# A change to a kernel

A Trainium2 kernel in raw Bass. Each change is traced through the code before it is run; then its result is given, and at the end why.

## The inputs

From the reference program:

~~~python
kernel_name = 'mk_decoder_preln_d2_seqx_r8_95ce6c'
~~~

The reference program's inputs, by name, type and shape:

~~~text
x: float32 [64, 128, 128]
ctx_512: float32 [64, 77, 64]
L0_attn_Wqkv: float32 [128, 384]
L0_attn_bqkv: float32 [384]
L0_attn_Wout: float32 [128, 128]
L0_attn_bout: float32 [128]
L0_attn_omega: float32 [2, 16, 8, 32]
L0_attn_quad_nodes: float32 [2]
L0_attn_quad_weights: float32 [2]
L0_xattn_Wq: float32 [128, 1024]
L0_xattn_Wk: float32 [64, 1024]
L0_xattn_Wv: float32 [64, 1024]
L0_xattn_Wo: float32 [1024, 128]
L0_xattn_bo: float32 [128]
L0_ffn_wqkv: float32 [2, 128, 1536]
L0_ffn_q_scale: float32 [2, 64]
L0_ffn_k_scale: float32 [2, 64]
L0_ffn_wo: float32 [2, 512, 128]
L0_ffn_ln_g: float32 [2, 128]
L0_ffn_ln_b: float32 [2, 128]
L0_ffn_w1: float32 [2, 128, 682]
L0_ffn_b1: float32 [2, 682]
L0_ffn_w2: float32 [2, 341, 128]
L0_ffn_b2: float32 [2, 128]
L1_attn_norm_weight: float32 [128]
L1_attn_fwd_W_in: float32 [772, 128]
L1_attn_fwd_conv_w: float32 [512, 4]
L1_attn_fwd_conv_b: float32 [512]
L1_attn_fwd_dt_bias: float32 [4]
L1_attn_fwd_A_log: float32 [4]
L1_attn_fwd_D: float32 [4]
L1_attn_fwd_norm_w: float32 [256]
L1_attn_fwd_W_out: float32 [128, 256]
L1_attn_bwd_W_in: float32 [772, 128]
L1_attn_bwd_conv_w: float32 [512, 4]
L1_attn_bwd_conv_b: float32 [512]
L1_attn_bwd_dt_bias: float32 [4]
L1_attn_bwd_A_log: float32 [4]
L1_attn_bwd_D: float32 [4]
L1_attn_bwd_norm_w: float32 [256]
L1_attn_bwd_W_out: float32 [128, 256]
L1_attn_proj_W: float32 [128, 256]
L1_attn_proj_b: float32 [128]
L1_xattn_Wq: float32 [128, 128]
L1_xattn_bq: float32 [128]
L1_xattn_Wk: float32 [64, 128]
L1_xattn_bk: float32 [128]
L1_xattn_Wv: float32 [64, 128]
L1_xattn_bv: float32 [128]
L1_xattn_Wo: float32 [128, 128]
L1_xattn_bo: float32 [128]
L1_ffn_W1: float32 [16, 128, 64]
L1_ffn_b1: float32 [16, 64]
L1_ffn_W2: float32 [16, 64, 128]
L1_ffn_b2: float32 [16, 128]
L1_ffn_Wr: float32 [128, 16]
L1_ffn_br: float32 [16]
~~~

## The kernel

This version passes the check below. Parts that the changes do not touch are left out, as marked.

~~~python
import itertools
from contextlib import ExitStack
import numpy as np
import concourse.bass as bass
from concourse import mybir
F32 = mybir.dt.float32
ALU = mybir.AluOpType
ACT = mybir.ActivationFunctionType
AX = mybir.AxisListType.X
T = 128
C = 128
LN_EPS = 1e-5
# ... lines 13 to 15 left out
        lanes = [(0, 1)] if len(sems) == 1 else [(0,), (1,)]
# ... lines 17 to 21 left out
        for sem in self.sems:
            eng.sem_inc(sem, self.per_trip)
    def did(self, name, lane):
        n = lane % len(self.sems)
        order = self.orders[n]
        assert order[self.next[n]] == (name, lane), (order[self.next[n]], name, lane)
        self.next[n] = (self.next[n] + 1) % self.per_trip
        return self.sems[n], 1
    def at(self, name, trip, lane, ago=0):
        n = lane % len(self.sems)
        place = self.orders[n].index((name, lane)) + 1
        return self.sems[n], trip * self.per_trip + (self.per_trip * (1 - ago) + place)
class Batch:
    def __init__(self, base, trip=None, turn=2):
        self.base, self.trip, self.turn, self.lane, self.slot = base, trip, turn, base % 2, base % 4
# ... lines 37 to 39 left out
    def loaded(self, k=16):
        fixed = self.base // 2 * k + k
        return fixed if self.trip is None else self.trip * (self.turn // 2 * k) + fixed
# ... lines 43 to 49 left out
    def index(self):
        return self.base if self.trip is None else self.trip * self.turn + self.base
class Stage:
    def __init__(self, sem, names, reach=2):
        self.sem, self.names, self.next, self.reach = sem, names.split(), 0, reach
    def start(self, eng):
        eng.sem_inc(self.sem, self.reach * len(self.names))
    def did(self, name):
        assert self.names[self.next] == name, (self.names[self.next], name)
        self.next = (self.next + 1) % len(self.names)
        return self.sem, 1
    def at(self, name, b, ago=0):
        per = len(self.names)
        return self.sem, b.times(per, (self.reach - ago) * per + self.names.index(name) + 1)
def pipeline(eng, count, depth, step, turn=2):
    first = -(-depth // turn) * turn
    first += (count - first) % turn
    for n in range(first):
        step(lambda lag: Batch(n - lag) if n >= lag else None)
    with eng.Fori(0, (count - first) // turn) as trip:
        for n in range(first, first + turn):
            step(lambda lag: Batch(n - lag, trip, turn))
    for n in range(count, count + depth):
        step(lambda lag: Batch(n - lag) if n - lag < count else None)
class Memory:
# ... lines 75 to 82 left out
    def sb(self, name, shape):
        return self.stack.enter_context(self.nc.sbuf_tensor(f"{self.prefix}_{name}", shape, F32, side=self.side))
    def weights(self, name, key):
        buf = self.sb(name, [128, sum(width for _, width in PACKED[key])])
# ... lines 87 to 91 left out
    def ps(self, name, shape):
        return self.stack.enter_context(self.nc.psum_tensor(f"{self.prefix}_{name}", shape, F32))
    def sem(self, name):
        self.sems.append(self.nc.alloc_semaphore(f"{self.prefix}_{name}"))
        return self.sems[-1]
    def lanes(self, name):
        return [self.sem(f"{name}{lane}") for lane in (0, 1)]
def flat(ap):
    return ap.rearrange("p b c -> p (b c)")
def row_bc(dram, n=128):
    return dram.partition_broadcast(n)
def diagonal(buf, blocks, step, width, rows=128):
    whole = buf[:]
    return bass.AP(tensor=whole.tensor, offset=whole.offset,
                   ap=[[whole.ap[0][0], rows], [step, blocks], [1, width]])
def constants(nc, g, block_scope):
    m = Memory(nc, block_scope, "k")
    g.ident = m.sb("ident", [128, 128])
    g.tri = m.sb("tri", [128, 128])
# ... lines 111 to 113 left out
def make_constants(pool, g, made):
    for buf, value in ((g.ident, 0.0), (g.tri, 1.0), (g.ones, 1.0), (g.local, 0.0)):
        pool.memset(buf[:], value).then_inc(made, 1)
    pool.wait_ge(made, 4)
    pool.affine_select(out=g.ident[:], in_=g.ident[:], compare_op=ALU.not_equal, fill=1.0,
                       base=0, pattern=[[-1, 128]], channel_multiplier=1).then_inc(made, 1)
    pool.affine_select(out=g.tri[:], in_=g.tri[:], compare_op=ALU.is_ge, fill=0.0,
                       base=0, pattern=[[1, 128]], channel_multiplier=-1).then_inc(made, 1)
    pool.affine_select(out=g.local[:], in_=g.local[:], compare_op=ALU.is_ge, fill=-1e30,
                       base=0, pattern=[[-1, 128]], channel_multiplier=1).then_inc(made, 1)
    pool.wait_ge(made, 7)
    pool.affine_select(out=g.local[:], in_=g.local[:], compare_op=ALU.is_ge, fill=-1e30,
                       base=64, pattern=[[1, 128]], channel_multiplier=-1).then_inc(made, 1)
def both(m, name, shape):
    return [m.sb(f"{name}{lane}", shape) for lane in (0, 1)]
def row_statistics(v, vec, trip, l, stats, mv, carrier, src):
    v.bn_stats(stats, src).then_inc(*vec.did("stats", l))
    v.wait_ge(*vec.at("stats", trip, l))
    v.memset(carrier, 0.0)
    v.bn_aggr(mv[:], stats).then_inc(*vec.did("mv", l))
def rsqrt_of_variance(sc, act, trip, l, rstd, mv, eps, ln="lnv", exp="rstd"):
    sc.activation(rstd[:, 0:1], mv[:, 1:2], ACT.Ln, bias=eps[:]).then_inc(*act.did(ln, l))
    sc.wait_ge(*act.at(ln, trip, l))
# ... lines 137 to 144 stand in the diff
        w, part = m.weights("w", "linear")
        wqkv, bqkv, wout, bout = (part[n] for n in ("wqkv", "bqkv", "wout", "bout"))
        omega = part["omega"].rearrange("p (q a r m) -> p q a r m", q=HALVES, a=2, r=R)
# ... lines 148 to 204 stand in the diff
                sp.dma_start(w[:], d["p_linear"]).then_inc(loaded, 16)
                def step(at):
# ... lines 207 to 216 stand in the diff
                sp.dma_start(g.cross_bo[:], row_bc(d["L0_xattn_bo"])).then_inc(g.fetched, 16)
            @block.gpsimd
            def _(gp):
# ... lines 220 to 236 stand in the diff
                        l = b.lane
                        qk = qkv[l][:, 0:2 * C].rearrange("p (h e) -> p h e", e=HD)
                        gp.wait_ge(*act_key.at("rn", b))
# ... lines 240 to 271 stand in the diff
                sc.activation(freq, freq, ACT.Sqrt).then_inc(prep, 1)
# ... lines 273 to 281 stand in the diff
                        l = b.lane
                        sc.wait_ge(*vec_qkv.at("ssm", b))
                        sc.activation(ss[l][:, 1], ss[l][:, 0], ACT.Ln, scale=2.0 ** 20).then_inc(*act_key.did("lnn"))
                        sc.wait_ge(*act_key.at("lnn", b))
                        sc.activation(ss[l][:, 2], ss[l][:, 1], ACT.Exp, scale=-0.5, bias=lnscale[:]
                                      ).then_inc(*act_key.did("rn"))
                    b = at(FEAT)
                    if b:
                        sc.wait_ge(*pe_feat.at("f", b))
                        sc.wait_ge(*pe_score1.at("s1", b, ago=2))
# ... lines 292 to 302 stand in the diff
                        sc.wait_ge(*vec_norm.at("mv", b))
# ... lines 304 to 337 stand in the diff
                            for a in (0, 1):
                                rows = slice(64 * a, 64 * a + 64)
# ... lines 340 to 355 stand in the diff
                                mm = te.matmul(feat[:, i, 2 * T * half:2 * T * half + 2 * T],
                                               omega[rows, half].rearrange("p a r m -> p (a r m)"),
                                               two(qkT[b.lane][rows]), start=True, stop=True)
                        mm.then_inc(*pe_feat.did("f"))
                    b = at(SCORE)
                    if b:
# ... lines 362 to 440 stand in the diff
                                       op1=ALU.subtract).then_inc(prep, 1)
                hi, lo = float(np.exp(np.float64(20.0))), float(np.exp(np.float64(-20.0)))
                v.tensor_scalar(high[:], fweight[:, 1:2], hi, None, ALU.mult)
                v.tensor_scalar(low[:], fweight[:, 1:2], lo, None, ALU.mult)
                scale = freq.unsqueeze(2).to_broadcast([C, R, M])
                for q in range(HALVES):
# ... lines 447 to 465 stand in the diff
                        v.wait_ge(x_in[l], b.loaded())
                        v.bn_stats(stats[l][:], xin[l][:]).then_inc(*vec_norm.did("stats"))
# ... lines 468 to 512 stand in the diff
                        v.wait_ge(*act_qkv.at("sq", b))
                        v.tensor_reduce(ss[l][:, 0], sq[l][:].rearrange("p (h e) -> p h e", e=HD), AX, ALU.add
# ... lines 515 to 521 stand in the diff
    HB = 6
    d = g.d
    with ExitStack() as stack:
        m = Memory(nc, stack, "ca")
        wqk, wvo, bo = g.wqk, g.wvo, g.cross_bo
        eps = m.sb("eps", [128, 1])
        stats, mv, rstd = both(m, "stats", [T, 6]), both(m, "mv", [T, 2]), both(m, "rstd", [T, 2])
        xn, xnT = both(m, "xn", [T, C]), both(m, "xnT", [C, T])
        ctx = both(m, "ctx", [S, CD])
        ctxT = both(m, "ctxT", [2 * CD, S])
        gT = both(m, "gT", [2 * CD, PAIRS, T])
        prob = [m.sb(f"prob{i}", [T, H, S]) for i in range(4)]
        mx, sm = both(m, "mx", [T, H]), both(m, "sm", [T, 2, H])
        probT = [m.sb(f"probT{l}", [S, 2, 2, 4, T]) for l in (0, 1)]
        oT = both(m, "oT", [2 * CD, PAIRS, T])
# ... lines 537 to 540 left out
        zeroed = m.sem("zeroed")
        t_in, c_in = m.lanes("t_in"), m.lanes("c_in")
        vec_norm = Stage(m.sem("vec_norm"), "stats mv xn")
        vec_soft = Stage(m.sem("vec_soft"), "max0 max1 sub0 sub1")
        vec_sum = Stage(m.sem("vec_sum"), "sum rsum")
        vec_out = Stage(m.sem("vec_out"), "x")
        act_norm = Stage(m.sem("act_norm"), "lnv rstd")
        act_turn = Stage(m.sem("act_turn"), "xnT")
        act_key = Stage(m.sem("act_key"), "gT")
        act_soft = Stage(m.sem("act_soft"), "exp")
        act_prob = Stage(m.sem("act_prob"), "pT0 pT1")
        act_out = Stage(m.sem("act_out"), "oT")
        pe_turn = Stage(m.sem("pe_turn"), "xnT")
        pe_key = Stage(m.sem("pe_key"), "g odd s")
        pe_prob = Stage(m.sem("pe_prob"), "pT0 pT1")
        pe_out = Stage(m.sem("pe_out"), "o y")
        pool_norm = Stage(m.sem("pool_norm"), "xb")
        pool_prob = Stage(m.sem("pool_prob"), "norm")
        NORM, TURN, KEY, SOFT, SUMS, PROB, OUT = range(7)
        NZERO = 1
        one = lambda b: flat(g.x[:, bass.ds(b.index, 1), :])
# ... lines 562 to 566 left out
        with nc.Block() as block:
            @block.sync
            def _(sp):
                sp.wait_ge(zeroed, NZERO)
                def step(at):
                    b = at(TURN)
                    if b:
                        index = b.index if b.trip is None else sp.snap(b.index)
                        src = d["ctx_T"][bass.ds(index, 1)].rearrange("b c s -> (b c) s")
# ... lines 576 to 579 left out
                    if b:
                        index = b.index if b.trip is None else sp.snap(b.index)
                        src = d["ctx_512"][bass.ds(index, 1)].rearrange("b s c -> (b s) c")
# ... lines 583 to 605 left out
                        gp.tensor_tensor(one(b), one(b), bo[:], ALU.add).then_inc(*pool_norm.did("xb"))
# ... lines 607 to 653 left out
            def _(te):
# ... lines 655 to 662 left out
                def step(at):
# ... lines 664 to 710 left out
                    if b:
# ... lines 712 to 715 left out
                        for i in range(PAIRS):
                            for a, j in ((0, i), (1, (i + HB) % PAIRS)):
                                rows, q = slice(CD * a, CD * a + CD), place(a, j)
# ... lines 719 to 727 left out
            def _(v):
# ... lines 729 to 731 left out
                def step(at):
                    b = at(SOFT)
                    if b:
                        l = b.lane
                        two = lambda ap: ap[:, 0:2 * HB].rearrange("p (a h) -> p a h", a=2)
# ... lines 737 to 776 left out
ROT_DIM = 64
def shape_tables():
    window, half = 64, np.arange(0, ROT_DIM, 2, dtype=np.float32)
# ... lines 780 to 788 left out
PACKED = {
# ... lines 790 to 798 left out
    "experts": (("w1", 1024), ("w2", 1024), ("b2", 128), ("wr", 16), ("b1", 1024), ("br", 16)),
}
def packed(key, parts):
    buf = np.zeros((128, sum(width for _, width in PACKED[key])), np.float32)
    start = 0
    for name, width in PACKED[key]:
        part = np.asarray(parts[name])
        part = np.broadcast_to(part, (128, width)) if part.ndim == 1 else part.reshape(part.shape[0], width)
        buf[:part.shape[0], start:start + width] = part
        start += width
    return buf
def laid_out(inputs):
# ... lines 811 to 817 stand in the diff
        omega[h, :, h // 2 % 2, h % 2] = d["L0_attn_omega"][:, h].swapaxes(0, 1)
    by_node = np.arange(128) // 32 % 2
    arrays["p_linear"] = packed("linear", {
        "wqkv": d["L0_attn_Wqkv"], "bqkv": d["L0_attn_bqkv"], "wout": d["L0_attn_Wout"], "bout": d["L0_attn_bout"],
        "omega": omega.reshape(heads * dim, -1), "node": column(d["L0_attn_quad_nodes"][by_node]),
        "fweight": column(d["L0_attn_quad_weights"][by_node]), "freq": d["L0_attn_quad_nodes"]})
    arrays["p_cross"] = packed("cross", {
        "wqT": chunks(d["L0_xattn_Wq"].T), "wkT": chunks(d["L0_xattn_Wk"].T), "wvT": chunks(d["L0_xattn_Wv"].T),
        "wo": chunks(d["L0_xattn_Wo"])})
    local, gated = [], []
    for layer in (0, 1):
        scales = [d[f"L0_ffn_{side}_scale"][layer] for side in "qk"]
        swapped = [np.roll(s, ROT_DIM // 2) for s in scales]
# ... lines 831 to 845 left out
    rows = lambda parts: np.stack(parts, axis=1)
# ... lines 847 to 866 left out
def local_attention(nc, g, layer):
    H, HD = 8, ROT_DIM
    PAIRS, INNER, HALF = H // 2, H * HD, C // 2
    d = g.d
    first = layer == 0
    with ExitStack() as stack:
        m = Memory(nc, stack, f"l{layer}")
        w, part = g.local_w[layer]
        wqkv = part["wqkv"].rearrange("p (a n) -> p a n", a=3)
# ... lines 876 to 884 left out
        sq, rc, rs = (both(m, n, [T, 2, H, HD]) for n in ("sq", "rc", "rs"))
# ... lines 886 to 890 left out
        mx, sm = both(m, "mx", [T, 2, PAIRS]), both(m, "sm", [T, 2, H])
        attT = both(m, "attT", [2 * HD, PAIRS, T])
# ... lines 893 to 896 left out
        zeroed, prep = m.sem("zeroed"), m.sem("prep")
# ... lines 898 to 907 left out
        act_turn = Stage(m.sem("act_turn"), "qT kT")
        act_exp = Stage(m.sem("act_exp"), "exp")
        act_att = Stage(m.sem("act_att"), "pT0 pT1 oT")
        pe_hT = Stage(m.sem("pe_hT"), "hT")
        pe_qk = Stage(m.sem("pe_qk"), "qk")
        pe_score = Stage(m.sem("pe_score"), "qT kT v s")
        pe_att = Stage(m.sem("pe_att"), "pT0 pT1 pv ao")
        pool_sum = Stage(m.sem("pool_sum"), "rot")
        pool_norm = Stage(m.sem("pool_norm"), "norm")
        pool_prob = Stage(m.sem("pool_prob"), "norm")
        pool_in = Stage(m.sem("pool_in"), "c0 y0")
        LOAD, READY, TURN, QKV, SCORE, SOFT, SUMS, ATT, OUT = range(9)
        NZERO = 10
        one = lambda ap, b: flat(ap[:, bass.ds(b.index, 1), :])
# ... lines 922 to 1177 left out
def gated_mlp(nc, g, layer):
# ... lines 1179 to 1181 left out
    Q, N = 4, 2 * T
    d = g.d
    last = layer == 1
    with ExitStack() as stack:
# ... lines 1186 to 1193 left out
        stats, mv = both(m, "stats", [T, Q, 6]), both(m, "mv", [T, Q, 2])
        lnv, rstd = both(m, "lnv", [T, Q]), both(m, "rstd", [T, Q])
        off, hin = both(m, "off", [T, Q, C]), both(m, "hin", [T, Q, C])
# ... lines 1197 to 1200 left out
        zeroed, h_in = m.sem("zeroed"), g.quad_in[layer]
# ... lines 1202 to 1206 left out
        vec_out = [Stage(m.sem(f"vec_out{half}"), "x") for half in (0, 1)]
# ... lines 1208 to 1211 left out
        pe_out = [Stage(m.sem(f"pe_out{half}"), "o") for half in (0, 1)]
        pool_norm = Stage(m.sem("pool_norm"), "c n", reach=4)
        pool_res = Stage(m.sem("pool_res"), "yb yx" if last else "yb")
        STAT, NORM, TURN, GATE, OUT = range(5)
        NZERO = 5
        residual = g.x if last else g.y
        quad = lambda ap, b: ap[:, bass.ds(b.index * Q, Q), :]
        one = lambda ap, b, i: flat(ap[:, bass.ds(b.index * Q + i, 1), :])
# ... lines 1220 to 1385 left out
    low = g.y[:, bass.ds(index * 4, 4), 0:C // 2]
    high = g.y[0:T - 1, bass.ds(index * 4, 4), C // 2:C]
# ... lines 1388 to 1398 left out
def prepare(nc, g):
    H, HD, CD = 16, 64, 64
    PAIRS = H // 2
    DIRS, TAPS, NH, DS = 2, 4, 4, 128
    DI, HEADS, HALVES = NH * HD, DIRS * NH, 2
# ... lines 1404 to 1493 left out
def mamba(nc, g):
    DIRS, TAPS, NH, HD, DS = 2, 4, 4, 64, 128
    DI = NH * HD
# ... lines 1497 to 1509 left out
        wx, wbc, wz, wdt, wout = g.wx, g.wbc, g.wz, g.wdt, g.wout
# ... lines 1511 to 1517 left out
        r, xn = both(m, "r", [T, C]), both(m, "xn", [T, C])
        stats, mv, rstd = both(m, "stats", [T, 6]), both(m, "mv", [T, 2]), both(m, "rstd", [T, 3])
        rms = both(m, "rms", [T, 3])
        xT = both(m, "xT", [C, PAD + T + PAD])
# ... lines 1522 to 1539 left out
        zeroed = m.sem("zeroed")
        series = " ".join(f"p{n}" for n in range(TERMS, 0, -1))
        vec_norm = Stage(m.sem("vec_norm"), "stats mv r xn")
# ... lines 1543 to 1547 left out
        vec_out = Stage(m.sem("vec_out"), "u acc x")
        act_norm = Stage(m.sem("act_norm"), "lnv rstd rvar lnq rms")
        act_turn = Stage(m.sem("act_turn"), "xT")
# ... lines 1551 to 1553 left out
        act_out = Stage(m.sem("act_out"), "usq lns rs")
# ... lines 1555 to 1557 left out
        pe_out = Stage(m.sem("pe_out"), "out")
        pool_norm = Stage(m.sem("pool_norm"), "xp xr")
# ... lines 1560 to 1562 left out
        NORM, TURN, PROJ, SEG, OUT = range(5)
        ORDER = [*SHIFTED, *[c for c in ((0, 0), (0, 1), (1, 0), (1, 1)) if c not in SHIFTED]]
        SILU = f"sb{NSH - 1}"
        one = lambda b: flat(g.x[:, bass.ds(b.index, 1), :])
        two = lambda ap: ap.rearrange("p a c -> p (a c)")
# ... lines 1568 to 1816 left out
                    v.tensor_scalar(xn[l][:], r[l][:], rms[l][:, 2:3], None, ALU.mult).then_inc(*vec_norm.did("xn"))
# ... lines 1818 to 1824 left out
                    v.tensor_scalar(row(3), row(2), 2.0, None, ALU.add).then_inc(*vec_dt.did("den"))
# ... lines 1826 to 1907 left out
                        v.tensor_tensor(two(xs[l][:]), x_ps[:], two(cbx), ALU.add).then_inc(*vec_x.did("xb"))
# ... lines 1909 to 1920 left out
    H, HD, CD, S = 16, 8, g.d["ctx_512"].shape[2], g.d["ctx_512"].shape[1]
    GROUPS = 4
    SLOT, WIDE = 16, 48
# ... lines 1924 to 1932 left out
        stats, mv, rstd = both(m, "stats", [T, 6]), both(m, "mv", [T, 2]), both(m, "rstd", [T, 2])
        xn, xnT, qT = both(m, "xn", [T, C]), both(m, "xnT", [C, T]), both(m, "qT", [C, T])
        ctxT, kT = both(m, "ctxT", [CD, S]), both(m, "kT", [C, S])
        kblock = both(m, "kblock", [C, 4, S])
        vpad = [m.sb(f"vpad{i}", [128, H // 2, 2 * WIDE]) for i in range(4)]
        prob = [m.sb(f"prob{i}", [T, H, S]) for i in range(4)]
        probT = both(m, "probT", [128, H, T])
        mx, rden = both(m, "mx", [T, H]), both(m, "rden", [T, H])
        oT = both(m, "oT", [128, 2, T])
        att, attT = both(m, "att", [T, C]), both(m, "attT", [C, T])
# ... lines 1943 to 1946 left out
        zeroed, prep, scaled, made = (m.sem(n) for n in ("zeroed", "prep", "scaled", "made"))
        c_in = m.lanes("c_in")
        vec_norm = Stage(m.sem("vec_norm"), "stats mv xn")
        vec_key = Stage(m.sem("vec_key"), "v")
        vec_soft = Stage(m.sem("vec_soft"), "max sub")
        vec_out = Stage(m.sem("vec_out"), "rden att attT x")
        act_norm = Stage(m.sem("act_norm"), "lnv rstd")
        act_turn = Stage(m.sem("act_turn"), "xnT")
        act_key = Stage(m.sem("act_key"), "qT kT")
        act_soft = Stage(m.sem("act_soft"), "exp")
        act_prob = Stage(m.sem("act_prob"), "pT0 pT1")
        act_out = Stage(m.sem("act_out"), "oT")
        pe_turn = Stage(m.sem("pe_turn"), "xnT")
        pe_key = Stage(m.sem("pe_key"), "qkv s")
        pe_prob = Stage(m.sem("pe_prob"), "pT0 pT1", reach=4)
        pe_out = Stage(m.sem("pe_out"), "pv pvT attT y")
        pool_norm = Stage(m.sem("pool_norm"), "xb")
        pool_key = Stage(m.sem("pool_key"), "kb")
        NORM, TURN, KEY, SOFT, PROB, OUT = 0, 1, 2, 3, 5, 6
        NZERO = 6
        by_head = lambda ap: ap.rearrange("p j (k e) -> p j k e", k=2)
        one = lambda b: flat(g.x[:, bass.ds(b.index, 1), :])
# ... lines 1969 to 2008 left out
                        gp.tensor_tensor(one(b), one(b), bo, ALU.add).then_inc(*pool_norm.did("xb"))
# ... lines 2010 to 2207 left out
                        v.tensor_copy(attT[b.lane][:], out_ps[:, 0:T]).then_inc(*vec_out.did("attT"))
# ... lines 2209 to 2222 left out
        xn, xnT = both(m, "xn", [T, C]), both(m, "xnT", [C, T])
        stats, mv, rstd = both(m, "stats", [T, 6]), both(m, "mv", [T, 2]), both(m, "rstd", [T, 2])
# ... lines 2225 to 2236 left out
        zeroed = m.sem("zeroed")
        vec_norm = Stage(m.sem("vec_norm"), "stats mv xn")
        vec_route = Stage(m.sem("vec_route"), "logit top chosen left mask plus gate")
        vec_hid = Stage(m.sem("vec_hid"), "hb")
        vec_out = Stage(m.sem("vec_out"), "x")
        act_norm = Stage(m.sem("act_norm"), "lnv rstd")
        act_turn = Stage(m.sem("act_turn"), "xnT")
        act_out = Stage(m.sem("act_out"), "gT hT0 hT1")
# ... lines 2245 to 2469 left out
~~~

## The check

Each version is built for the chip and then run in the instruction-level simulator with its race detector on. The run must end, and the outputs must be finite and agree with the reference within bounds. A version can fail by a data race, a semaphore race, a deadlock, NaN or inf, wrong values, a read of memory that it has not written, or a refusal by the build. The simulator fills memory that was never written with NaN and refuses most reads of bytes that still belong to an earlier tile.

## Change 1, to the kernel above

~~~diff
--- before.py
+++ after.py
@@ -137,8 +137,8 @@
     sc.activation(rstd[:, 1:2], rstd[:, 0:1], ACT.Exp, scale=-0.5).then_inc(*act.did(exp, l))
 def linear_attention(nc, g):
     H, HD, M, R = 16, 8, 32, 2
-    GROUPS, HALVES = 4, 2
-    SLOT, WIDE = 16, 48
+    GROUPS, HALVES, QUADS = 4, 2, 4
+    WINDOW, APART = 32, 40
     d = g.d
     with ExitStack() as stack:
         m = Memory(nc, stack, "la")
@@ -148,57 +148,50 @@
         freq, node = part["freq"], part["node"]
         fweight = m.sb("fweight", [128, 2])
         fbias, low, high = m.sb("fbias", [128, 2]), m.sb("low", [128, 1]), m.sb("high", [128, 1])
-        xin, xn = both(m, "xin", [T, C]), both(m, "xn", [T, C])
-        off = both(m, "off", [T, C])
+        centre, wcentred = m.sb("centre", [C, C]), m.sb("wcentred", [C, 3 * C])
+        xin, xT = both(m, "xin", [T, C]), both(m, "xT", [C, T])
         stats, mv, rstd = both(m, "stats", [T, 6]), both(m, "mv", [T, 2]), both(m, "rstd", [T, 2])
-        xnT = both(m, "xnT", [C, T])
         qkv, sq = both(m, "qkv", [T, 3 * C]), both(m, "sq", [T, 2 * C])
         ss = both(m, "ss", [T, 3, 2 * H])
         eps, lnscale = m.sb("eps", [128, 1]), m.sb("lnscale", [128, 1])
         qkT = both(m, "qkT", [C, 2, T])
         ef = both(m, "ef", [128, GROUPS, HALVES, 2, T])
         sm = both(m, "sm", [T, 2, 2, 2, HALVES, T])
-        vpad = [m.sb(f"vpad{i}", [T, H // 2, 2 * WIDE]) for i in range(4)]
-        oT = both(m, "oT", [128, 2, T])
-        rden = both(m, "rden", [T, 2, H])
-        att, attT = both(m, "att", [T, C]), both(m, "attT", [C, T])
+        vpad = [m.sb(f"vpad{i}", [T, QUADS, 4 * APART]) for i in range(4)]
+        onepad = m.sb("onepad", [T, 4 * APART])
+        rden, attT = both(m, "rden", [C, 2, T]), both(m, "attT", [C, T])
         feat = m.ps("feat", [128, GROUPS, 512])
         score = m.ps("score", [128, 2, 4, T])
         front = m.ps("front", [128, 512])
         turned = m.ps("turned", [128, 4, T])
-        loaded, zeroed, prep, made = (m.sem(n) for n in ("loaded", "zeroed", "prep", "made"))
-        x_in = m.lanes("x_in")
+        loaded, zeroed, prep, made, centred = (m.sem(n) for n in ("loaded", "zeroed", "prep", "made", "centred"))
+        x_in, xT_in = m.lanes("x_in"), m.lanes("xT_in")
         vec_norm = Stage(m.sem("vec_norm"), "stats mv")
         vec_qkv = Stage(m.sem("vec_qkv"), "qkv ss ssm")
+        vec_mask = Stage(m.sem("vec_mask"), "m0")
         vec_mask1 = Stage(m.sem("vec_mask1"), "m1")
-        vec_feat = Stage(m.sem("vec_feat"), "clip0")
-        pool_feat = Stage(m.sem("pool_feat"), "clip1")
-        vec_mask = Stage(m.sem("vec_mask"), "m0")
         vec_out = Stage(m.sem("vec_out"), "den rden att")
         vec_last = Stage(m.sem("vec_last"), "x")
         act_norm = Stage(m.sem("act_norm"), "lnv rstd")
-        act_turn = Stage(m.sem("act_turn"), "xnT")
         act_qkv = Stage(m.sem("act_qkv"), "sq")
         act_key = Stage(m.sem("act_key"), "lnn rn")
         act_keyT = Stage(m.sem("act_keyT"), "qkT")
         act_feat = Stage(m.sem("act_feat"), "e0 e1")
-        act_out = Stage(m.sem("act_out"), "oT")
-        act_att = Stage(m.sem("act_att"), "attT")
         pe_feat = Stage(m.sem("pe_feat"), "f")
         pe_score = Stage(m.sem("pe_score"), "s0")
         pe_score1 = Stage(m.sem("pe_score1"), "s1")
-        pe_out = Stage(m.sem("pe_out"), "pv pvT attT", reach=4)
+        pe_out = Stage(m.sem("pe_out"), "pv", reach=4)
         pe_qkv = Stage(m.sem("pe_qkv"), "qkv")
         pe_last = Stage(m.sem("pe_last"), "y")
         pe_key = Stage(m.sem("pe_key"), "qkT")
-        pe_norm = Stage(m.sem("pe_norm"), "xnT")
-        pool_norm = Stage(m.sem("pool_norm"), "c xn xb")
+        pool_norm = Stage(m.sem("pool_norm"), "xb")
         pool_key = Stage(m.sem("pool_key"), "qkn v")
-        NORM, QKV, KEY, FEAT, SCORE, OUT, LAST = range(7)
-        NLOAD, NZERO, NMADE = 16, 6, 8
+        pool_feat = Stage(m.sem("pool_feat"), "clip0 clip1")
+        NORM, QKV, KEY, FEAT, SCORE, OUT = range(6)
+        NLOAD, NZERO, NMADE = 16, 7, 8
         two = lambda ap: ap.rearrange("p a c -> p (a c)")
-        by_head = lambda buf: buf[:].rearrange("p j (k e) -> p j k e", k=2)
         many = lambda ap: ap.rearrange("p i h a t -> p (i h a t)")
+        apart = lambda buf: buf[:].rearrange("p j (k w) -> p j k w", w=APART)
         with nc.Block() as block:
             @block.sync
             def _(sp):
@@ -207,10 +200,13 @@
                     b = at(NORM)
                     if b:
                         index = b.index if b.trip is None else sp.snap(b.index)
-                        src = d["x"][bass.ds(index, 1)].rearrange("b t c -> (b t) c")
+                        rows = d["x"][bass.ds(index, 1)].rearrange("b t c -> (b t) c")
+                        turned_rows = d["x_T"][bass.ds(index, 1)].rearrange("b c t -> (b c) t")
                         sp.wait_ge(*pool_norm.at("xb", b, ago=2))
-                        sp.dma_start(xin[b.lane][:], src).then_inc(x_in[b.lane], 16)
-                pipeline(sp, g.NB, LAST + 2, step, turn=4)
+                        sp.dma_start(xin[b.lane][:], rows).then_inc(x_in[b.lane], 16)
+                        sp.wait_ge(*pe_qkv.at("qkv", b, ago=2))
+                        sp.dma_start(xT[b.lane][:], turned_rows).then_inc(xT_in[b.lane], 16)
+                pipeline(sp, g.NB, OUT + 1, step, turn=4)
                 sp.dma_start(g.cross_w[:], d["p_cross"]).then_inc(g.fetched, 16)
                 sp.dma_start(g.state_w[:], d["p_state"]).then_inc(g.fetched, 16)
                 sp.dma_start(g.steps_w[:], d["p_steps"]).then_inc(g.fetched, 16)
@@ -220,17 +216,16 @@
                 make_constants(gp, g, made)
                 for i in range(4):
                     gp.memset(vpad[i][:], 0.0).then_inc(zeroed, 1)
+                gp.memset(onepad[:], 0.0).then_inc(zeroed, 1)
                 gp.memset(eps[:], LN_EPS).then_inc(zeroed, 1)
                 gp.memset(lnscale[:], 10.0 * float(np.log(2.0))).then_inc(zeroed, 1)
                 gp.wait_ge(zeroed, NZERO)
-                for i in range(4):
-                    gp.memset(by_head(vpad[i])[:, :, :, HD:HD + 1], 1.0).then_inc(zeroed, 1)
+                gp.memset(onepad[:].rearrange("p (k w) -> p k w", w=APART)[:, :, 0:HD], 1.0).then_inc(zeroed, 1)
                 for stage in (pool_norm, pool_key, pool_feat):
                     stage.start(gp)
                 gp.wait_ge(loaded, NLOAD)
-                gp.wait_ge(prep, 8)
                 gp.wait_ge(made, NMADE)
-                gp.wait_ge(zeroed, NZERO + 4)
+                gp.wait_ge(zeroed, NZERO + 1)
                 def step(at):
                     b = at(KEY)
                     if b:
@@ -240,32 +235,24 @@
                         gp.tensor_tensor(qk, qk, ss[l][:, 2].unsqueeze(2).to_broadcast([T, 2 * H, HD]), ALU.mult
                                          ).then_inc(*pool_key.did("qkn"))
                         gp.wait_ge(*pe_out.at("pv", b, ago=4))
-                        split = lambda ap: ap.rearrange("p (j k e) -> p j k e", k=2, e=HD)
-                        gp.tensor_tensor(by_head(vpad[b.slot])[:, :, :, 0:HD], split(qkv[l][:, 2 * C:3 * C]),
+                        split = lambda ap: ap.rearrange("p (j k e) -> p j k e", k=4, e=HD)
+                        gp.tensor_tensor(apart(vpad[b.slot])[:, :, :, 0:HD], split(qkv[l][:, 2 * C:3 * C]),
                                          split(g.ones[:]), ALU.mult
                                          ).then_inc(*pool_key.did("v"))
+                    b = at(FEAT)
+                    if b:
+                        for u in (0, 1):
+                            f = many(ef[b.lane][:, 2 * u:2 * u + 2])
+                            gp.wait_ge(*act_feat.at(f"e{u}", b))
+                            gp.wait_ge(made, NMADE)
+                            gp.tensor_scalar(f, f, high[:, 0:1], low[:, 0:1], ALU.min, ALU.max
+                                             ).then_inc(*pool_feat.did(f"clip{u}"))
                     b = at(NORM)
                     if b:
-                        l = b.lane
-                        gp.wait_ge(*act_norm.at("rstd", b))
-                        gp.tensor_tensor(off[l][:], xin[l][:], mv[l][:, 0:1].to_broadcast([T, C]), ALU.subtract
-                                         ).then_inc(*pool_norm.did("c"))
-                        gp.wait_ge(*pool_norm.at("c", b))
-                        gp.wait_ge(*pe_norm.at("xnT", b, ago=2))
-                        gp.tensor_tensor(xn[l][:], off[l][:], rstd[l][:, 1:2].to_broadcast([T, C]), ALU.mult
-                                         ).then_inc(*pool_norm.did("xn"))
-                        if at(FEAT):
-                            gp.wait_ge(*act_feat.at("e1", at(FEAT)))
-                        gp.tensor_tensor(flat(g.x[:, bass.ds(b.index, 1), :]), xin[l][:], bout, ALU.add
+                        gp.wait_ge(x_in[b.lane], b.loaded())
+                        gp.tensor_tensor(flat(g.x[:, bass.ds(b.index, 1), :]), xin[b.lane][:], bout, ALU.add
                                          ).then_inc(*pool_norm.did("xb"))
-                    elif at(FEAT):
-                        gp.wait_ge(*act_feat.at("e1", at(FEAT)))
-                    b = at(FEAT)
-                    if b:
-                        f = many(ef[b.lane][:, 2:4])
-                        gp.tensor_scalar(f, f, high[:, 0:1], low[:, 0:1], ALU.min, ALU.max
-                                         ).then_inc(*pool_feat.did("clip1"))
-                pipeline(gp, g.NB, LAST + 2, step, turn=4)
+                pipeline(gp, g.NB, OUT + 1, step, turn=4)
             @block.scalar
             def _(sc):
                 sc.wait_ge(prep, 3)
@@ -273,9 +260,10 @@
                 sc.activation(fweight[:, 1:2], fweight[:, 0:1], ACT.Sqrt).then_inc(prep, 1)
                 sc.preload_act_table_set("natural_log_exp_and_others")
                 sc.activation(fbias[:, 1:2], fbias[:, 0:1], ACT.Ln).then_inc(prep, 1)
-                for stage in (act_norm, act_turn, act_qkv, act_key, act_keyT, act_feat, act_out, act_att):
+                for stage in (act_norm, act_qkv, act_key, act_keyT, act_feat):
                     stage.start(sc)
                 sc.wait_ge(prep, 8)
+                sc.wait_ge(zeroed, NZERO + 1)
                 def step(at):
                     b = at(KEY)
                     if b:
@@ -292,11 +280,15 @@
                         for u in (0, 1):
                             sc.activation(many(ef[b.lane][:, 2 * u:2 * u + 2]), two(feat[:, 2 * u:2 * u + 2]), ACT.Exp,
                                           bias=fbias[:, 0:1]).then_inc(*act_feat.did(f"e{u}"))
-                    b = at(OUT)
-                    if b:
-                        sc.wait_ge(*pe_out.at("pv", b))
-                        sc.wait_ge(*pe_out.at("pvT", b, ago=2))
-                        sc.activation(two(oT[b.lane][:]), feat[:, 0, 0:2 * T], ACT.Copy).then_inc(*act_out.did("oT"))
+                    b = at(KEY)
+                    if b:
+                        sc.wait_ge(*pe_key.at("qkT", b))
+                        sc.wait_ge(*pe_feat.at("f", b, ago=2))
+                        sc.activation(two(qkT[b.lane][:]), two(turned[:, 0:2]), ACT.Copy).then_inc(*act_keyT.did("qkT"))
+                    b = at(QKV)
+                    if b:
+                        sc.wait_ge(*vec_qkv.at("qkv", b))
+                        sc.activation(sq[b.lane][:], qkv[b.lane][:, 0:2 * C], ACT.Square).then_inc(*act_qkv.did("sq"))
                     b = at(NORM)
                     if b:
                         l = b.lane
@@ -304,34 +296,18 @@
                         sc.activation(rstd[l][:, 0:1], mv[l][:, 1:2], ACT.Ln, bias=eps[:]).then_inc(*act_norm.did("lnv"))
                         sc.wait_ge(*act_norm.at("lnv", b))
                         sc.activation(rstd[l][:, 1:2], rstd[l][:, 0:1], ACT.Exp, scale=-0.5).then_inc(*act_norm.did("rstd"))
-                    b = at(QKV)
-                    if b:
-                        sc.wait_ge(*vec_qkv.at("qkv", b))
-                        sc.activation(sq[b.lane][:], qkv[b.lane][:, 0:2 * C], ACT.Square).then_inc(*act_qkv.did("sq"))
-                    b = at(KEY)
-                    if b:
-                        sc.wait_ge(*pe_key.at("qkT", b))
-                        sc.wait_ge(*pe_feat.at("f", b, ago=2))
-                        sc.activation(two(qkT[b.lane][:]), two(turned[:, 0:2]), ACT.Copy).then_inc(*act_keyT.did("qkT"))
-                    b = at(OUT)
-                    if b:
-                        sc.wait_ge(*pe_out.at("attT", b))
-                        sc.wait_ge(*pe_last.at("y", b, ago=2))
-                        sc.activation(attT[b.lane][:], turned[:, 2], ACT.Copy).then_inc(*act_att.did("attT"))
-                    b = at(NORM)
-                    if b:
-                        sc.wait_ge(*pe_norm.at("xnT", b))
-                        sc.wait_ge(*pe_qkv.at("qkv", b, ago=2))
-                        sc.activation(xnT[b.lane][:], front[:, 3 * C:4 * C], ACT.Copy).then_inc(*act_turn.did("xnT"))
-                pipeline(sc, g.NB, LAST + 2, step, turn=4)
+                pipeline(sc, g.NB, OUT + 1, step, turn=4)
             @block.tensor
             def _(te):
-                for stage in (pe_feat, pe_score, pe_score1, pe_out, pe_qkv, pe_last, pe_key, pe_norm):
+                for stage in (pe_feat, pe_score, pe_score1, pe_out, pe_qkv, pe_last, pe_key):
                     stage.start(te)
                 te.wait_ge(loaded, NLOAD)
+                te.wait_ge(centred, 1)
+                te.matmul(front[:, 0:3 * C], centre[:], wqkv, start=True, stop=True).then_inc(centred, 1)
+                te.wait_ge(centred, 3)
                 te.wait_ge(prep, 8)
                 te.wait_ge(made, NMADE)
-                te.wait_ge(zeroed, NZERO + 4)
+                te.wait_ge(zeroed, NZERO + 1)
                 def scores(b, u):
                     for i2 in (0, 1):
                         for half in range(HALVES):
@@ -340,16 +316,19 @@
                                 mm = te.matmul(score[:, a, 2 * i2 + half], ef[b.lane][rows, 2 * u + i2, half, 1],
                                                ef[b.lane][rows, 2 * u + i2, half, 0], start=True, stop=True)
                     return mm
+                def weighted(b, out, window):
+                    for k in range(4):
+                        for j in range(QUADS):
+                            h = 4 * j + k
+                            mm = te.matmul(turned[32 * j:32 * j + 32, out], window(j, k),
+                                           sm[b.lane][:, h // 8, h % 2, h // 4 % 2, h // 2 % 2],
+                                           start=(k == 0), stop=(k == 3))
+                    return mm
                 def step(at):
                     b = at(FEAT)
                     if b:
                         te.wait_ge(*act_keyT.at("qkT", b))
                         te.wait_ge(*act_feat.at("e1", b, ago=1))
-                        if at(LAST):
-                            te.wait_ge(*act_out.at("oT", at(LAST)))
-                            te.wait_ge(*vec_out.at("att", at(LAST)))
-                        if at(LAST + 1):
-                            te.wait_ge(*vec_last.at("x", at(LAST + 1)))
                         for half in range(HALVES):
                             for i in range(GROUPS):
                                 rows = slice(32 * i, 32 * i + 32)
@@ -362,79 +341,50 @@
                         te.wait_ge(*pool_feat.at("clip1", b))
                         te.wait_ge(*vec_mask.at("m0", b))
                         scores(b, 1).then_inc(*pe_score1.did("s1"))
-                    b = at(OUT)
-                    if b:
-                        te.wait_ge(*vec_mask1.at("m1", b))
-                        te.wait_ge(*pool_key.at("v", b))
-                        te.wait_ge(*act_out.at("oT", b, ago=1))
-                        if at(FEAT):
-                            te.wait_ge(*act_feat.at("e0", at(FEAT)))
-                        for i in (0, 1):
-                            for k in (0, 1):
-                                for j in range(4):
-                                    rows, h = slice(32 * j, 32 * j + 32), 8 * i + 2 * j + k
-                                    mm = te.matmul(feat[rows, 0, T * i:T * i + T], vpad[b.slot][:, 4 * i + j, 32 * k:32 * k + 32],
-                                                   sm[b.lane][:, h // 8, h % 2, h // 4 % 2, h // 2 % 2],
-                                                   start=(k == 0), stop=(k == 1))
-                        mm.then_inc(*pe_out.did("pv"))
                     b = at(QKV)
                     if b:
-                        te.wait_ge(*act_turn.at("xnT", b))
+                        te.wait_ge(xT_in[b.lane], b.loaded())
                         te.wait_ge(*vec_qkv.at("qkv", b, ago=1))
-                        te.matmul(front[:, 0:3 * C], xnT[b.lane][:], wqkv, start=True, stop=True
+                        te.matmul(front[:, 0:3 * C], xT[b.lane][:], wcentred[:], start=True, stop=True
                                   ).then_inc(*pe_qkv.did("qkv"))
-                    b = at(LAST)
-                    if b:
-                        te.wait_ge(*act_att.at("attT", b))
-                        te.wait_ge(*vec_last.at("x", b, ago=1))
-                        if at(FEAT):
-                            te.wait_ge(*act_feat.at("e1", at(FEAT)))
-                        te.matmul(feat[:, 3, 0:C], attT[b.lane][:], wout, start=True, stop=True
-                                  ).then_inc(*pe_last.did("y"))
-                    b = at(OUT)
-                    if b:
-                        te.wait_ge(*act_out.at("oT", b))
-                        te.wait_ge(*vec_out.at("att", b, ago=1))
-                        for i in (0, 1):
-                            mm = te.transpose(feat[:, 1, T * i:T * i + T], oT[b.lane][:, i], g.ident[:])
-                        mm.then_inc(*pe_out.did("pvT"))
                     b = at(KEY)
                     if b:
                         te.wait_ge(*pool_key.at("qkn", b))
                         te.wait_ge(*act_keyT.at("qkT", b, ago=1))
-                        if at(LAST):
-                            te.wait_ge(*act_att.at("attT", at(LAST)))
                         for a in (0, 1):
                             mm = te.transpose(turned[:, a], qkv[b.lane][:, C * a:C * a + C], g.ident[:])
                         mm.then_inc(*pe_key.did("qkT"))
+                    b = at(OUT)
+                    if b:
+                        te.wait_ge(*vec_out.at("att", b))
+                        te.wait_ge(*vec_last.at("x", b, ago=1))
+                        te.matmul(front[:, 3 * C:4 * C], attT[b.lane][:], wout, start=True, stop=True
+                                  ).then_inc(*pe_last.did("y"))
                     b = at(FEAT)
                     if b:
-                        te.wait_ge(*vec_feat.at("clip0", b))
+                        te.wait_ge(*pool_feat.at("clip0", b))
                         te.wait_ge(*vec_mask1.at("m1", b, ago=1))
                         scores(b, 0).then_inc(*pe_score.did("s0"))
-                    b = at(OUT)
-                    if b:
-                        te.wait_ge(*vec_out.at("att", b))
-                        if at(KEY):
-                            te.wait_ge(*act_keyT.at("qkT", at(KEY)))
-                        elif at(LAST):
-                            te.wait_ge(*act_att.at("attT", at(LAST)))
-                        te.transpose(turned[:, 2], att[b.lane][:], g.ident[:]).then_inc(*pe_out.did("attT"))
-                    b = at(NORM)
-                    if b:
-                        te.wait_ge(*pool_norm.at("xn", b))
-                        te.wait_ge(*act_turn.at("xnT", b, ago=1))
-                        if at(QKV):
-                            te.wait_ge(*vec_qkv.at("qkv", at(QKV)))
-                        te.transpose(front[:, 3 * C:4 * C], xn[b.lane][:], g.ident[:]).then_inc(*pe_norm.did("xnT"))
-                pipeline(te, g.NB, LAST + 2, step, turn=4)
+                    b = at(SCORE)
+                    if b:
+                        te.wait_ge(*vec_mask1.at("m1", b))
+                        te.wait_ge(*pool_key.at("v", b))
+                        te.wait_ge(*vec_out.at("att", b, ago=1))
+                        weighted(b, 2, lambda j, k: vpad[b.slot][:, j, WINDOW * k:WINDOW * k + WINDOW])
+                        weighted(b, 3, lambda j, k: onepad[:, WINDOW * k:WINDOW * k + WINDOW]
+                                 ).then_inc(*pe_out.did("pv"))
+                pipeline(te, g.NB, OUT + 1, step, turn=4)
             @block.vector
             def _(v):
+                v.wait_ge(made, NMADE)
+                v.tensor_scalar(centre[:], g.ident[:], 1.0 / C, None, ALU.subtract).then_inc(centred, 1)
                 v.wait_ge(loaded, NLOAD)
                 v.tensor_scalar(freq, freq, 0.0, 2.0, ALU.max, ALU.mult).then_inc(prep, 1)
                 v.tensor_scalar(fweight[:, 0:1], part["fweight"], 0.0, 1.0 / M, ALU.max, ALU.mult).then_inc(prep, 1)
                 v.wait_ge(prep, 2)
                 v.tensor_scalar(fbias[:, 0:1], fweight[:, 0:1], 2.0 ** -60, 2.0 ** 60, ALU.max, ALU.min).then_inc(prep, 1)
+                v.wait_ge(centred, 2)
+                v.tensor_copy(wcentred[:], front[:, 0:3 * C]).then_inc(centred, 1)
                 v.wait_ge(prep, 3)
                 v.wait_ge(prep, 6)
                 v.scalar_tensor_tensor(out=fbias[:, 0:1], in0=fbias[:, 1:2], scalar=0.5, in1=node, op0=ALU.mult,
@@ -447,19 +397,49 @@
                     for a in (0, 1):
                         mm = v.tensor_tensor(omega[:, q, a], omega[:, q, a], scale, ALU.mult)
                 mm.then_inc(prep, 1)
-                for stage in (vec_norm, vec_qkv, vec_mask1, vec_feat, vec_mask, vec_out, vec_last):
+                for stage in (vec_norm, vec_qkv, vec_mask1, vec_mask, vec_out, vec_last):
                     stage.start(v)
                 v.wait_ge(prep, 8)
-                v.wait_ge(made, NMADE)
+                def mask(b, u, vec, name):
+                    v.tensor_tensor(sm[b.lane][:, u].rearrange("p a i h t -> p (a i h) t"),
+                                    score[:].rearrange("p a i t -> p (a i) t"),
+                                    g.tri[:].unsqueeze(1).to_broadcast([T, 8, T]), ALU.mult
+                                    ).then_inc(*vec.did(name))
                 def step(at):
                     b = at(SCORE)
                     if b:
                         v.wait_ge(*pe_score.at("s0", b))
                         v.wait_ge(*pe_out.at("pv", b, ago=2))
-                        v.tensor_tensor(sm[b.lane][:, 0].rearrange("p a i h t -> p (a i h) t"),
-                                        score[:].rearrange("p a i t -> p (a i) t"),
-                                        g.tri[:].unsqueeze(1).to_broadcast([T, 8, T]), ALU.mult
-                                        ).then_inc(*vec_mask.did("m0"))
+                        mask(b, 0, vec_mask, "m0")
+                    b = at(OUT)
+                    if b:
+                        l = b.lane
+                        v.wait_ge(*pe_out.at("pv", b))
+                        v.tensor_scalar(rden[l][:, 0], turned[:, 3], 1e-6, None, ALU.max).then_inc(*vec_out.did("den"))
+                        v.wait_ge(*vec_out.at("den", b))
+                        v.reciprocal(rden[l][:, 1], rden[l][:, 0]).then_inc(*vec_out.did("rden"))
+                        v.wait_ge(*vec_out.at("rden", b))
+                        v.wait_ge(*pe_last.at("y", b, ago=2))
+                        v.tensor_tensor(attT[l][:], turned[:, 2], rden[l][:, 1], ALU.mult).then_inc(*vec_out.did("att"))
+                    b = at(SCORE)
+                    if b:
+                        v.wait_ge(*pe_score1.at("s1", b))
+                        mask(b, 1, vec_mask1, "m1")
+                    b = at(QKV)
+                    if b:
+                        l = b.lane
+                        v.wait_ge(*pe_qkv.at("qkv", b))
+                        v.wait_ge(*act_norm.at("rstd", b))
+                        v.wait_ge(*pe_key.at("qkT", b, ago=2))
+                        v.wait_ge(*pool_key.at("v", b, ago=2))
+                        v.scalar_tensor_tensor(out=qkv[l][:], in0=front[:, 0:3 * C], scalar=rstd[l][:, 1:2], in1=bqkv,
+                                               op0=ALU.mult, op1=ALU.add).then_inc(*vec_qkv.did("qkv"))
+                    b = at(OUT)
+                    if b:
+                        one = flat(g.x[:, bass.ds(b.index, 1), :])
+                        v.wait_ge(*pe_last.at("y", b))
+                        v.wait_ge(*pool_norm.at("xb", b))
+                        v.tensor_tensor(one, one, front[:, 3 * C:4 * C], ALU.add).then_inc(*vec_last.did("x"))
                     b = at(NORM)
                     if b:
                         l = b.lane
@@ -468,45 +448,6 @@
                         v.wait_ge(*vec_norm.at("stats", b))
                         v.memset(rstd[l][:, 1:2], 0.0)
                         v.bn_aggr(mv[l][:], stats[l][:]).then_inc(*vec_norm.did("mv"))
-                    b = at(SCORE)
-                    if b:
-                        v.wait_ge(*pe_score1.at("s1", b))
-                        v.tensor_tensor(sm[b.lane][:, 1].rearrange("p a i h t -> p (a i h) t"),
-                                        score[:].rearrange("p a i t -> p (a i) t"),
-                                        g.tri[:].unsqueeze(1).to_broadcast([T, 8, T]), ALU.mult
-                                        ).then_inc(*vec_mask1.did("m1"))
-                    b = at(FEAT)
-                    if b:
-                        v.wait_ge(*act_feat.at("e0", b))
-                        f = many(ef[b.lane][:, 0:2])
-                        v.tensor_scalar(f, f, high[:, 0:1], low[:, 0:1], ALU.min, ALU.max
-                                        ).then_inc(*vec_feat.did("clip0"))
-                    b = at(QKV)
-                    if b:
-                        l = b.lane
-                        v.wait_ge(*pe_qkv.at("qkv", b))
-                        v.wait_ge(*pe_key.at("qkT", b, ago=2))
-                        v.wait_ge(*pool_key.at("v", b, ago=2))
-                        v.tensor_tensor(qkv[l][:], front[:, 0:3 * C], bqkv, ALU.add).then_inc(*vec_qkv.did("qkv"))
-                    b = at(LAST)
-                    if b:
-                        one = flat(g.x[:, bass.ds(b.index, 1), :])
-                        v.wait_ge(*pe_last.at("y", b))
-                        v.wait_ge(*pool_norm.at("xb", b))
-                        v.tensor_tensor(one, one, feat[:, 3, 0:C], ALU.add).then_inc(*vec_last.did("x"))
-                    b = at(OUT)
-                    if b:
-                        l = b.lane
-                        pvT = feat[:, 1, 0:2 * T].rearrange("p (h e) -> p h e", e=SLOT)
-                        v.wait_ge(*pe_out.at("pvT", b))
-                        v.tensor_scalar(rden[l][:, 0], pvT[:, :, HD], 1e-6, None, ALU.max).then_inc(*vec_out.did("den"))
-                        v.wait_ge(*vec_out.at("den", b))
-                        v.reciprocal(rden[l][:, 1], rden[l][:, 0]).then_inc(*vec_out.did("rden"))
-                        v.wait_ge(*vec_out.at("rden", b))
-                        v.wait_ge(*pe_out.at("attT", b, ago=2))
-                        v.tensor_tensor(att[l][:].rearrange("p (h e) -> p h e", e=HD), pvT[:, :, 0:HD],
-                                        rden[l][:, 1].unsqueeze(2).to_broadcast([T, H, HD]), ALU.mult
-                                        ).then_inc(*vec_out.did("att"))
                     b = at(QKV)
                     if b:
                         l = b.lane
@@ -515,7 +456,7 @@
                                         ).then_inc(*vec_qkv.did("ss"))
                         v.wait_ge(*vec_qkv.at("ss", b))
                         v.tensor_scalar(ss[l][:, 0], ss[l][:, 0], 1e-24, None, ALU.max).then_inc(*vec_qkv.did("ssm"))
-                pipeline(v, g.NB, LAST + 2, step, turn=4)
+                pipeline(v, g.NB, OUT + 1, step, turn=4)
 def cross_attention(nc, g):
     H, HD, CD, S = 16, 64, g.d["ctx_512"].shape[2], g.d["ctx_512"].shape[1]
     PAIRS = H // 2
@@ -811,7 +752,8 @@
     d = {name: np.asarray(a) for name, a in inputs.items()}
     column = lambda a: a.reshape(-1, 1)
     chunks = lambda a: a.reshape(-1, 128, *a.shape[1:]).swapaxes(0, 1)
-    arrays = {"ctx_T": np.ascontiguousarray(np.swapaxes(d["ctx_512"], 1, 2))}
+    arrays = {"ctx_T": np.ascontiguousarray(np.swapaxes(d["ctx_512"], 1, 2)),
+              "x_T": np.ascontiguousarray(np.swapaxes(d["x"], 1, 2))}
     reps, heads, dim, feats = d["L0_attn_omega"].shape
     omega = np.zeros((heads, dim, 2, 2, reps, feats), np.float32)
     for h in range(heads):
~~~

### Trace

1. The diff in order.
- Constants: SLOT and WIDE go; QUADS=4, WINDOW=32, APART=40 come.
- Buffers: `centre`, `wcentred`, `xT`, `onepad`, a wider `vpad`, `rden` and `attT` as [C, ...]; `xn`, `off`, `xnT`, `oT`, `att` go.
- Semaphores: `centred`, `xT_in` lanes; `act_turn`, `act_out`, `act_att`, `pe_norm`, `vec_feat` go; `clip0` moves to Pool.
- SP: a second load per batch, from `x_T`.
- Pool: `onepad`, both clips, `xb` waits on `x_in`.
- ACT: order FEAT, KEY, QKV, NORM.
- PE: centring matmul, `weighted` into `turned` 2 and 3, `y` into `front[:, 384:512]`.
- DVE: centring, `mask`, OUT from `turned`, fused QKV.
- Host: `x_T`.

2. PSUM banks. `feat` is 4 banks, `score` [128,2,4,128] is 2, `front` 1, `turned` 1: eight of eight. `front` now holds qkv in columns 0:384 and `y` in 384:512; `turned` holds qkT in 0:256, weighted values in 256:384 and weighted ones in 384:512. Each bank is shared by PE writes and by DVE or ACT reads.

3. `front`. PE writes qkv (QKV) and `y` (OUT). DVE reads qkv in QKV and `y` in OUT. In one step: PE qkv(b), then KEY, then `y`. Between PE qkv and PE `y` is the DVE qkv read; does anything order PE `y` after it? PE waits before `y`: `vec_out.at("att", b_out)` and `vec_last ago=1`. In DVE step order, att(OUT) comes before the QKV read. So while DVE reads `front[:, 0:384]`, PE may write `front[:, 384:512]`. Is there an indirect order? PE KEY in between waits `pool_key.at("qkn", b_key)`, which concerns batch b_qkv-1. The DVE QKV read of the current step follows `mask m1`, which needs PE s1 from this step, earlier on PE. So between qkv and `y` on PE there is no wait on this step's `vec_qkv "qkv"`. With ACT: `act_keyT ago=1` is the previous batch. So PE's `y` matmul and DVE's `scalar_tensor_tensor` touch one bank on the same quadrants, unordered.

4. Is the bank conflict real, and does the old code guard it? The old NORM transpose into `front[:, 3 * C:4 * C]` carried `if at(QKV): te.wait_ge(*vec_qkv.at("qkv", at(QKV)))`, precisely this guard. The new `y` has no such line. The reverse direction: the DVE `y` read (OUT) against the next PE qkv(QKV) write, one step later. PE qkv waits `vec_qkv qkv ago=1`, which on DVE precedes the `y` read of the same step. Does any earlier PE wait in the next step imply the `y` read? PE's next step: FEAT waits `qkT` on ACT and `act_feat e1 ago=1`; SCORE waits `vec_mask "m0"` for this step's SCORE batch. DVE does m0 at the start of its step, after the previous step's OUT read in queue order; m0's completion follows on DVE, whose queue is strict FIFO. So that direction is ordered when SCORE is live.

5. Same question for the order of `y` versus qkv read, checked with numbers. Middle step n: NORM=n, QKV=n-1, KEY=n-2, FEAT=n-3, SCORE=n-4, OUT=n-5. PE sequence: f(n-3); s1(n-4) after m0(n-4); qkv(n-1); qkT(n-2) after qkn(n-2); `y`(n-5) after att(n-5) and x(n-6). DVE sequence: m0(n-4), den, rden, att(n-5), m1(n-4), qkv(n-1), x(n-5) after `y`(n-5). `qkn`(n-2) needs rn(n-2), which needs ssm(n-2), the final DVE item of step n-1. So PE's `y` is released once att(n-5), qkn(n-2) and act_keyT(n-3) have arrived, none of which waits for the DVE read of qkv(n-1). The DVE read of qkv starts after PE qkv and `act_norm rstd(n-1)`, from the previous step. Nothing holds either side: `y` waits for nothing later, and DVE qkv does not wait for `y`. The pair is free.

6. `turned`. PE writes qkT columns 0:256 (KEY), ACT copies them; PE `weighted` writes columns 256:512 (SCORE); DVE reads in OUT. PE `weighted`(n-4) follows s0(n-3), behind `pool_feat clip0(n-3)`, which needs `e0(n-3)`. ACT's order is KEY rn, FEAT e0 and e1, then the qkT copy (n-2). `m1`, `v(n-2)`-era waits do not include the ACT qkT copy: `weighted` waits `vec_mask1 m1(n-4)`, `pool_key v(n-4)`, `att(n-5)`. So PE may write `turned` while ACT reads columns 0:256. s0(n-3) waits clip0, not qkT. The old code held `act_keyT.at("qkT", at(KEY))` before its transpose into `turned[:, 2]`; that line went too. This is a second unordered pair on one bank.

7. `turned` the other way: PE qkT(n-2) against DVE reading columns 256:512 for OUT(n-5), issued by weighted in step n-1. DVE's att(n-5) precedes m1, in step n; PE qkT waits qkn(n-2) and `act_keyT(n-3)`. Neither implies att(n-5). qkn depends on ssm in step n-1. PE s1 in step n waits m0, which precedes den on DVE. So den, or att, can run beside the qkT transpose: a third pair.

8. Does the check flag same-bank, different-column access? The Trainium skill's PSUM page says TensorE-write against a VectorE or ScalarE read in one bank and quadrant raises PSUM_COLLISION, disjoint columns included. The removed guards show that the passing code separated exactly these. Whether the detector works by bytes or bank is then the remaining doubt.

9. Byte-level checks. `xin`: the reload waits `xb ago=2`, and Pool reads xin in `xb`; bn_stats also reads xin. Formerly `xb` followed rstd, which followed stats. Now Pool waits `x_in` and `act_norm` is gone from Pool. Is DVE's bn_stats(b-2) ordered before the load of b? SP waits `xb(b-2)` and `pe_qkv qkv(b-2)`, the latter after the first load; SP's previous step waited qkv(b-3) only. No bn_stats link is carried by `xT_in`. Could Pool's xb(b-2) finish and the load of b begin before bn_stats(b-2)? Pool's step n-2 ends with xb after clip waits on e1(n-5), and SP issues load n in step n. DVE in step n-2 does bn_stats(n-2) after m1(n-6) and x(n-7). Pool in step n-2 waits on rn(n-4), which needs ssm(n-4) of DVE step n-3, and clips. SP also waited qkv(n-3) on PE, which occurs in PE step n-2 after m0(n-6); DVE bn_stats comes later in that step. So the load of n can overwrite `xin` before bn_stats(n-2) reads it: a true byte-level race.

10. Other places. The centring matrix is I-1/C, symmetric, so `centre.T @ wqkv` is the centred weight; `wcentred` is copied before `centred` reaches 3. `onepad` is 160 wide with ones at 40k+0:8; window k begins at 32k, so its ones sit at 8k: correct rows 32j+8k+e. SBUF operands are written first. `attT` rows follow head order. No deadlock is seen: `y` needs att, and att needs pv from the previous step.

11. Weighing. Values agree and waits progress, but steps 3, 6, 7 and 9 leave accesses unordered, and step 9 is on the same bytes, independent of any bank rule. The forecast is a data race.

Verdict before the run: it fails with a data race (chance of passing: 4 in 100).

### Result

The version failed with a data race.

~~~text
RaceCondition: Single-core race (core 0)
WRITE(la_xin0) without proper synchronization with prior op READ(la_xin0) which is DVE instruction #13, but this WRITE is only synchronized with DVE instructions through #0. The current op is SDMA packets on HWDGE queue of SP (qSPDynamicHW) engines 0,1,2,3,4,5,6,7,8,9,10,11,12,13,14,15 (#5 on engine 0).
Prior Instruction I-1680 : DVE BNStats wait:S[la_x_in0]>=16 out=[dt.float32@la_stats0_set:[[6, 128], [1, 6]]] in=[dt.float32@la_xin0_set:[[128, 128], [1, 128]]]  update:S[la_vec_norm]++1
Current Instruction I-62 :  SP DMACopy wait:S[la_pool_norm]>=3 out=[dt.float32@la_xin0_set:[[128, 128], [1, 128]]] in=[dt.float32@in_x_set+32768:[[128, 128], [1, 128]]] queue=qSPDynamicHW mode=Copy oob_is_err=True cce_op=AluOpType.bypass single_packet=False ant_dge_precooked=True  update:S[la_x_in0]+=16
~~~

## Trying a fix

Step 9: batch 2's load into la_xin0 (offset 32768) waits la_pool_norm>=3, which counts `xb` of batch 0 but not DVE #13, batch 0's `bn_stats`. SP, issuing the overwrite, must wait for `stats`. The bank pairs of steps 3, 6 and 7 need their missing waits on PE too.

~~~diff
--- before.py
+++ after.py
@@ -204,4 +204,5 @@
                         turned_rows = d["x_T"][bass.ds(index, 1)].rearrange("b c t -> (b c) t")
                         sp.wait_ge(*pool_norm.at("xb", b, ago=2))
+                        sp.wait_ge(*vec_norm.at("stats", b, ago=2))
                         sp.dma_start(xin[b.lane][:], rows).then_inc(x_in[b.lane], 16)
                         sp.wait_ge(*pe_qkv.at("qkv", b, ago=2))
@@ -352,4 +353,6 @@
                         te.wait_ge(*pool_key.at("qkn", b))
                         te.wait_ge(*act_keyT.at("qkT", b, ago=1))
+                        if at(OUT):
+                            te.wait_ge(*vec_out.at("att", at(OUT)))
                         for a in (0, 1):
                             mm = te.transpose(turned[:, a], qkv[b.lane][:, C * a:C * a + C], g.ident[:])
@@ -359,4 +362,6 @@
                         te.wait_ge(*vec_out.at("att", b))
                         te.wait_ge(*vec_last.at("x", b, ago=1))
+                        if at(QKV):
+                            te.wait_ge(*vec_qkv.at("qkv", at(QKV)))
                         te.matmul(front[:, 3 * C:4 * C], attT[b.lane][:], wout, start=True, stop=True
                                   ).then_inc(*pe_last.did("y"))
@@ -371,4 +376,6 @@
                         te.wait_ge(*pool_key.at("v", b))
                         te.wait_ge(*vec_out.at("att", b, ago=1))
+                        if at(KEY):
+                            te.wait_ge(*act_keyT.at("qkT", at(KEY)))
                         weighted(b, 2, lambda j, k: vpad[b.slot][:, j, WINDOW * k:WINDOW * k + WINDOW])
                         weighted(b, 3, lambda j, k: onepad[:, WINDOW * k:WINDOW * k + WINDOW]
~~~

The load now follows both readers of `xin`. The PE waits order `y` after the qkv read, the `qkT` transposes after `att`, and `weighted` after the `qkT` copy, which also separates ACT from DVE on `turned`. The risk is a deadlock, but each awaited event needs only PE work issued earlier in the same step or before. Left-out lines could still hide a second fault; a pass is likely. Chance of passing: 86 in 100.

The patched version passed the check.

The pass confirms that the four hunks together leave no race or deadlock that the check reports; the version was not run on a chip. The `stats` wait cures the `xin` fault and keeps the change. The three PE waits were not tested alone, so the pass does not show that the check needs them. They give up the overlap of `y` with the qkv read, of the transposes with `att`, and of `weighted` with the `qkT` copy.

## Why change 1 failed

The rule is that the reload of a buffer must be ordered after every reader of it, and the message reports a breach of it. In the passing kernel Pool waited `act_norm.at("rstd", b)` before `xb`. Since `rstd` follows `mv`, which follows `stats`, the semaphore of `xb` then covered `bn_stats` as well as Pool's own reads of `xin`, `c` and `xb`. A chip is exposed to the same fault: by the Trainium skill's architecture page engines synchronise only through semaphores, and none linked this read to the DMA. No run on a chip has shown corrupted statistics.

The trace in hindsight. The forecast was right, and step 9 decided it. It has one false phrase, "SP's previous step waited qkv(n-3) only": SP also waited `pool_norm.at("xb", b, ago=2)`, there `xb` of batch n-3. The finding stands, since that wait does not cover `bn_stats` of batch n-2 either. The runs do not settle step 8's doubt whether the checker works by bank: the failing run stopped at `xin`, and the patched version already orders the bank pairs. Those of steps 3, 6 and 7 follow from the code and were not run to a report. Step 1's "a wider `vpad`" holds for its rows alone, which grow from 96 to 160 columns: there are 4 of them in place of 8, so each buffer shrinks from 768 to 640 columns.

To carry over. When a change moves or weakens the wait in front of the instruction whose semaphore frees a buffer for reloading, list every reader of that buffer and check that the remaining chain still reaches each one, from the first reload on.
